# A change to a kernel

A Trainium2 kernel in raw Bass. Each change is traced through the code before it is run; then its result is given, and at the end why.

## The inputs

From the reference program:

~~~python
kernel_name = 'mk_perceiver_d1_seqx_r2_b2b66c'
~~~

The reference program's inputs, by name, type and shape:

~~~text
x: float32 [1, 256, 512]
ctx_1024: float32 [1, 25088, 512]
L0_xattn_Wq: float32 [512, 512]
L0_xattn_Wk: float32 [512, 512]
L0_xattn_Wv: float32 [512, 512]
L0_xattn_Wo: float32 [512, 512]
L0_attn_Wqk: float32 [512, 1024]
L0_attn_bqk: float32 [1024]
L0_attn_Wv: float32 [512, 512]
L0_attn_bv: float32 [512]
L0_attn_Wn: float32 [512, 16]
L0_attn_bn: float32 [16]
L0_attn_Wo: float32 [512, 512]
L0_attn_bo: float32 [512]
L0_ffn_w1_w: float32 [2048, 512]
L0_ffn_w1_s: float32 [2048]
L0_ffn_w2_w: float32 [2048, 512]
L0_ffn_w2_s: float32 [2048]
L0_ffn_h1_w: float32 [2048, 2048]
L0_ffn_h1_s: float32 [2048]
L0_ffn_h2_w: float32 [2048, 2048]
L0_ffn_h2_s: float32 [2048]
L0_ffn_w3_w: float32 [512, 2048]
L0_ffn_w3_s: float32 [512]
~~~

## The kernel

This version passes the check below. Parts that the changes do not touch are left out, as marked.

~~~python
from contextlib import ExitStack
import numpy as np
import concourse.bass as bass
from concourse import mybir
F32 = mybir.dt.float32
F32R = mybir.dt.float32r
I32 = mybir.dt.int32
BF16 = mybir.dt.bfloat16
ALU = mybir.AluOpType
ACT = mybir.ActivationFunctionType
P = 128
L = 256
E = 512
S = 25088
H = 16
D = E // H
HID = 2048
KE = E // P
KH = HID // P
LT = L // P
HG = P // D
G = H // HG
CH = 512
NC = S // CH
TC = CH // P
HE = E // 2
HS = CH // 2
EPS = 1e-5
UNIT = KH * P
assert NC * CH == S and G == TC == KE
def f32(ap):
    return ap.bitcast(F32)
class Chain:
    def __init__(self, engine, sem):
        self.engine, self.sem, self.n = engine, sem, 0
    def add(self, instruction):
        self.n += 1
        instruction.then_inc(self.sem, 1)
        return self.n
    def wait(self, n):
        self.engine.wait_ge(self.sem, n)
class Layernorm:
    def __init__(self, nc, dve, x, xn, stats, mv, chain, var_ready, sd_ready, done):
        self.nc, self.dve, self.x, self.xn, self.stats, self.mv = nc, dve, x, xn, stats, mv
        self.chain, self.var_ready, self.sd_ready, self.done = chain, var_ready, sd_ready, done
    def sums(self, a, at, part):
        self.chain.wait(self.chain.add(self.nc.vector.bn_stats(self.stats[:, part, :], self.x[:, a, at])))
    def variance(self, a, parts):
        self.nc.vector.bn_aggr(self.mv[:, a, 0:2], self.stats[:, parts, :]).then_inc(self.var_ready, 1)
    def moments(self, a):
        self.sums(a, slice(0, E), a)
        self.variance(a, a)
    def inverse(self, a):
        self.dve.wait_ge(self.sd_ready, self.done + a + 1)
        self.chain.wait(self.chain.add(self.nc.vector.reciprocal(self.mv[:, a, 3:4], self.mv[:, a, 2:3])))
    def normalised(self, a, at, xn_ready):
        mv = self.mv
        self.nc.vector.tensor_scalar(self.xn[:, a, at], self.x[:, a, at], mv[:, a, 0:1], mv[:, a, 3:4],
                                     ALU.subtract, ALU.mult).then_inc(xn_ready, 1)
def root(nc, act, keep, mv, var_ready, sd_ready, done, a):
    act.wait_ge(var_ready, done + a + 1)
    nc.scalar.activation(mv[:, a, 2:3], mv[:, a, 1:2], ACT.Sqrt, bias=keep["eps"][:]).then_inc(sd_ready, 1)
def table(nc, keep, function):
    one = keep["one"]
    keep["tables"] += 1
    nc.scalar.activation(one[:, keep["tables"]:keep["tables"] + 1], one[:, 0:1], function)
def keep_clock(nc, keep, to, n):
    zeros = keep["zeros"]
    for _ in range(n):
        nc.tensor.matmul(to, zeros[:, 0:P], zeros[:], start=True, stop=True, skip_group_check=True)
def cross_attention(nc, x, ctxT, wqT, wkT, wvT, woT, wqk, wv, bv, wo, w_all, biases, keep):
    ident, x1, qst, next_weights = keep["ident"], keep["x1"], keep["rows"][0], keep["weights"][1]
    with ExitStack() as stack:
        def sb(name, shape, dt=F32):
            return stack.enter_context(nc.sbuf_tensor(name, shape, dt))
        sem, block = keep["sem"], keep["block"]
        first_w = keep["weights"][0][:, :, :, :].rearrange("p a k n -> p (a k n)").rearrange(
            "p (i k h n) -> p i k h n", i=8, k=2, h=2)
        def gap(name, floats):
            sb(name, [P, floats])
        gap("before_x_combos", 64)
        xc = sb("x_combos", [P, 7, 2, 2, HS], F32R)
        gap("before_more_weights", 16)
        more_w = sb("more_weights", [P, 7, 2, 2, HE], F32R)
        wk, wv_c = [first_w[:, i] for i in range(7)], [more_w[:, i] for i in range(7)]
        raw, tmp = sb("ctx_raw", [P, KE, CH]), sb("x_sum", [P, 2, HS])
        gap("before_k_stack", 48)
        kst, kst_f32 = keep["two_types"](stack, "k_stack", [P, 2, 2, HG, 2, HS])
        parts_r, parts = keep["two_types"](stack, "parts", [P, 4, 2, HS])
        kc, vt = parts[:, 0:3], parts[:, 3]
        kr_hi, kr_lo = sb("k_rows_hi", [P, 2, 2, HS], F32R), sb("k_rows_lo", [P, 2, 2, HS], F32R)
        v_r, v = keep["two_types"](stack, "v", [P, 2, TC, E])
        probs = sb("probs", [P, RING_U, HG * L])
        stats, mv = sb("ln_stats", [P, LT, 6]), sb("ln_mv", [P, LT, 4])
# ... lines 95 to 97 left out
        def as_rows(ap):
            return ap.rearrange("p a b -> p (a b)").rearrange("p (k n) -> p k n", k=KE)
# ... lines 100 to 102 left out
        xn = probs[:, 5, :].rearrange("p (a n) -> p a n", a=LT)
        spare = kst_f32[:, 1, :, :, :, :].rearrange("p i j r n -> p (i j r n)")
        wk_sum = spare[:, 0:2048].rearrange("p (i k n) -> p i k n", i=4, k=2)
        xnT = spare[:, 2048:3072].rearrange("p (k l) -> p k l", k=KE)
        wv_sum = probs[:, 4:6, :].rearrange("p a b -> p (a b)").rearrange("p (i k n) -> p i k n", i=4, k=2)
        qr_hi, qr_lo = (parts_r[:, 2 * b:2 * b + 2, :, :].rearrange("p a r n -> p (a r n)") for b in range(2))
        def as_groups(rows):
            return f32(rows).rearrange("p (g l) -> p g l", g=G)
        w21 = v_r[:, 1, :, :].rearrange("p a n -> p (a n)").rearrange("p (w k b n) -> p w k b n", w=2, k=2, b=2)
        sc = [stack.enter_context(nc.psum_tensor(f"sc{i}", [P, HG * L], F32)) for i in range(2)]
        kp = stack.enter_context(nc.psum_tensor("kp", [P, CH], F32))
        vp = stack.enter_context(nc.psum_tensor("vp", [P, E], F32))
        acc = stack.enter_context(nc.psum_tensor("acc", [P, G, L], F32))
        k2, v2 = (p[:].rearrange("p (r n) -> p r n", r=2) for p in (kp, vp))
        k0 = (k2, sc[0][:, 0:CH].rearrange("p (r n) -> p r n", r=2), k2, k2)
        x_loaded, wq_loaded, wo_loaded = sem("x_loaded"), sem("wq_loaded"), sem("wox_loaded")
        wv_loaded, ctx_loaded = [sem(f"wv_loaded{i}") for i in range(2)], sem("ctx_loaded")
        wk_loaded, ctx0_loaded = [sem(f"wk_loaded{i}") for i in range(3)], [sem(f"ctx0_loaded{i}") for i in range(3)]
        ident_zero, const_ready, chain = sem("ident_zero"), sem("const_ready"), sem("dve_chain")
        var_ready, sd_ready, xn_ready = sem("var_ready"), sem("sd_ready"), sem("xn_ready")
        xnT_made, xnT_ready, q_made = sem("xnT_made"), sem("xnT_ready"), sem("q_made")
        one_ready, zeros_ready = sem("one_ready"), sem("zeros_ready")
        xn1_ready, xn1T_made, xn1T_ready = sem("xn1_ready"), sem("xn1T_made"), sem("xn1T_ready")
        bv_loaded, v1_made, v1_ready = sem("bv_loaded"), sem("v1_made"), sem("v1_ready")
        q_hi, q_lo, q_moved, q_stacked = sem("q_hi"), sem("q_lo"), sem("q_moved"), sem("q_stacked")
        wk_summed, wv_summed = sem("wk_summed"), sem("wv_summed")
        wk_hi, wv_hi, wk_ready, wv_ready = sem("wk_hi"), sem("wv_hi"), sem("wk_ready"), sem("wv_ready")
        x_step, x_hi, x_ready = sem("x_step"), sem("x_hi"), sem("x_ready")
        k_made, kt_saved, k11_hi, k11_lo = sem("k_made"), sem("kt_saved"), sem("k11_hi"), sem("k11_lo")
        k_sum, k_hi, k_lo = sem("k_sum"), sem("k_hi"), sem("k_lo")
        hi_moved, lo_moved = [sem(f"hi_moved{q}") for q in range(4)], [sem(f"lo_moved{q}") for q in range(4)]
        hi_twice = [sem(f"hi_twice{q}") for q in range(4)]
        x0_hi, x0_ready = sem("x0_hi"), sem("x0_ready")
        k0_made, v0_made, v0_saved = sem("k0_made"), sem("v0_made"), sem("v0_saved")
        v_made, vt_saved, v11_saved, v_sum = sem("v_made"), sem("vt_saved"), sem("v11_saved"), sem("v_sum")
        scores_ready, probs_ready, probs_used = sem("scores_ready"), sem("probs_ready"), sem("probs_used")
        piece_loaded = [sem(f"piece_loaded{i}") for i in range(2)]
        piece_used = sem("piece_used")
        o_saved, o_projected, x1_ready = sem("o_saved"), sem("o_projected"), sem("x1_ready")
        x_rows = x[0].rearrange("(a p) n -> p a n", p=P)
        SCALE = float(D) ** -0.5
        MOVED = HG * 16
        keep |= {"v_made": v_made, "v_sum": v_sum, "o_projected": o_projected, "v1_ready": v1_ready,
                 "xn1T_ready": xn1T_ready}
        def quarter(w, i, j):
            return w[:, 2 * j:2 * j + 2, HE * i:HE * (i + 1)]
        FIRST_W, COMBOS = ((0, 0), (0, 1), (1, 0), (1, 1)), (6, 3, 4, 7)
        def w_part(w, w_of, lower_left, s, n):
            if n <= 4:
                i, j = FIRST_W[n - 1]
                return quarter(w, i, j), (w_of[0], w_of[1], w21[:, lower_left], w_of[4])[n - 1]
            return s[:, n - 5], w_of[COMBOS[n - 5] - 1]
        X0 = ((0, 0, 1), (1, 0, 2), (0, 1, 6), (1, 1, 7))
        def x0_part(n):
            k, j, slot = X0[n - 1]
            return quarter(raw, j, k), xc[:, slot - 1]
        def x_source(r, i):
            b11, b12, b21, b22 = (quarter(r, j, k) for k in range(2) for j in range(2))
            return (b11, b21, tmp[:], b12, tmp[:], b11, b22)[i - 1]
        QUADRANT = ((0, 0), (1, 0), (1, 1), (0, 1))
        def v_at(par, q):
            i, j = QUADRANT[q]
            return v[:, par, 2 * j:2 * j + 2, HE * i:HE * (i + 1)]
        BY_HALF = [(t, g) for half, groups in enumerate(((0, 1, 2, 3), (2, 3, 0, 1))) for pair in (groups[:2], groups[2:])
                   for t in (2 * half, 2 * half + 1) for g in pair]
        GROUPS_DONE = (2, 3, 0, 1)
        N = TC * G
        PLACE = (4, 5, 2, 3, 6, 7, 8, 0, 1)
        def unit_of(par, n):
            return n + N * (1 - par)
        def place(par, n):
            return PLACE[unit_of(par, n) % RING_U]
        def weighed_of(par, n):
            u = unit_of(par, n)
            before = u - RING_U if u >= RING_U else max(w for w in range(2 * N) if w % RING_U == u) - 2 * N
            return before + 1 - N * (1 - par)
        SUMS = {3: ("t", 3), 4: ("t", 2), 5: ("t", 1), 6: (2, 2), 7: (3, 3)}
        K_PART = {"t": 0, 1: 0, 2: 2, 3: 1}
        LOOPED = (NC - 5) // 2 * 2
        assert LOOPED == UNITS and UNIT == TC * PIECE
        def chunks(engine, one):
            def flags(c):
                return c == 0, c + 1 < NC, c + 2 < NC, False
            one(0, 0, *flags(0))
            with engine.Fori(0, LOOPED // 2) as i:
                one(i * 2 + 1, 1, False, True, True, True)
                one(i * 2 + 2, 0, False, True, True, True)
            for c in range(LOOPED + 1, NC):
                one(c, c % 2, *flags(c))
        @block.sync
        def _(sp):
# ... lines 194 to 220 left out
            def stack_queries():
                to = f32(qst[:, :, :, :])
                sp.wait_ge(q_hi, 1)
                for j in range(HG):
                    sp.dma_start(to[0:D, j, :, :], as_groups(qr_hi)[D * j:D * (j + 1)]).then_inc(q_moved, 16)
                sp.wait_ge(q_moved, MOVED)
                sp.dma_start(to[D:2 * D], to[0:D]).then_inc(q_stacked, 16)
# ... lines 228 to 236 left out
            sp.dma_start(keep["bqk"][:], bqk).then_inc(keep["bias_loaded"], 16)
            sp.dma_start(keep["bn"][:], bn).then_inc(keep["bias_loaded"], 16)
            def one(c, par, first, k_next, split_next, looped):
                m = c + 1
                if k_next:
                    for q in range(4):
                        stack_rows(m, q, True)
            chunks(sp, one)
            sp.wait_ge(x_ready, 7 * (NC - 1))
            sp.dma_start(wo_sb[:], woT).then_inc(wo_loaded, 16)
            sp.wait_ge(k_made, (NC - 1) * 7)
            sp.dma_start(next_weights[:, 0, :, :], wv).then_inc(keep["wv_loaded"], 16)
            sp.dma_start(next_weights[:, 1, :, :], wqk[:, :, 0:E]).then_inc(keep["wqk_loaded"], 16)
            sp.dma_start(next_weights[:, 2, :, :], wqk[:, :, E:2 * E]).then_inc(keep["wqk_loaded"], 16)
            sp.dma_start(next_weights[:, 3, :, :], wo).then_inc(keep["wo_loaded"], 16)
            sp.dma_start(bias, bv.partition_broadcast(P)).then_inc(bv_loaded, 16)
        @block.gpsimd
        def _(pool):
            nc.gpsimd.memset(keep["eps"][:], EPS).then_inc(one_ready, 1)
            nc.gpsimd.memset(keep["one"][:, 0:1], 1.0).then_inc(one_ready, 1)
            nc.gpsimd.memset(zeros[:], 0.0).then_inc(zeros_ready, 1)
            nc.gpsimd.memset(bits[:], 0).then_inc(piece_used, 1)
            nc.gpsimd.memset(ident[:], 0.0).then_inc(ident_zero, 1)
            pool.wait_ge(ident_zero, 1)
            nc.gpsimd.affine_select(out=ident[:], in_=ident[:], compare_op=ALU.not_equal, fill=1.0,
                                    base=0, pattern=[[-1, P]], channel_multiplier=1).then_inc(const_ready, 1)
        @block.scalar
        def _(act):
            for k in range(2):
                nc.scalar.dma_start(quarter(raw, 0, k), quarter(ctxT[0], 0, k)).then_inc(ctx0_loaded[k], 16)
            act.wait_ge(one_ready, 2)
            table(nc, keep, ACT.Sqrt)
            def queries_from(a):
                act.wait_ge(xnT_made, a + 1)
                nc.scalar.activation(xnT[:, :, a * P:(a + 1) * P], sc[1][:, a * E:(a + 1) * E].rearrange(
                    "p (k l) -> p k l", k=KE), ACT.Copy).then_inc(xnT_ready, 1)
            def sigmoid(c, par, n, at, first):
                t, g = at
                act.wait_ge(scores_ready, c * (TC * G) + (n + 1))
                if not first:
                    act.wait_ge(probs_used, c * N + weighed_of(par, n))
                elif n >= RING_U:
                    act.wait_ge(probs_used, weighed_of(par, n))
                elif t == 0:
                    act.wait_ge(wv_ready if g >= 2 else wk_ready, 8)
                nc.scalar.activation(probs[:, place(par, n), :], sc[g % 2][:], ACT.Sigmoid).then_inc(probs_ready, 1)
            def k_part(m):
                act.wait_ge(k_made, (m - 1) * 7 + 1)
                nc.scalar.activation(kc[:, 0, :, :], k2, ACT.Copy).then_inc(kt_saved, 1)
            def v_part(m):
                act.wait_ge(v_made, (m - 1) * 7 + 1)
                nc.scalar.activation(vt[:], v2, ACT.Copy).then_inc(vt_saved, 1)
            def k_first(m, first=False):
                act.wait_ge(k_made, (m - 1) * 7 + 2)
                if not first:
                    act.wait_ge(hi_moved[2], m * MOVED)
                nc.scalar.activation(kr_hi[:, 0, :, :], k2, ACT.Copy).then_inc(k11_hi, 1)
            def v_first(m, par):
                act.wait_ge(v_made, (m - 1) * 7 + 2)
                nc.scalar.activation(v_at(par, 0), v2, ACT.Copy).then_inc(v11_saved, 1)
            def wk_round(n):
                if n <= 4:
                    act.wait_ge(wk_loaded[n - 1 if n <= 2 else 2], 16)
                else:
                    act.wait_ge(wk_summed, n - 4)
                source, to = w_part(wk_raw, wk, 0, wk_sum, n)
                nc.scalar.activation(to[:, :, 0, :], source, ACT.Copy).then_inc(wk_hi, 1)
            def wv_round(n):
                if n <= 4:
                    act.wait_ge(wv_loaded[FIRST_W[n - 1][0]], 16)
                else:
                    act.wait_ge(wv_summed, n - 4)
                source, to = w_part(wv_raw, wv_c, 1, wv_sum, n)
                nc.scalar.activation(to[:, :, 0, :], source, ACT.Copy).then_inc(wv_hi, 1)
            def x0_round(n):
                act.wait_ge(ctx0_loaded[n - 1 if n <= 2 else 2], 16)
                source, to = x0_part(n)
                nc.scalar.activation(to[:, :, 0, :], source, ACT.Copy).then_inc(x0_hi, 1)
            def k0_part(q):
                act.wait_ge(k0_made, q + 1)
                if q >= 2:
                    act.wait_ge(hi_moved[q - 2], MOVED)
                nc.scalar.activation(kr_hi[:, q % 2, :, :], k0[q], ACT.Copy).then_inc(k_hi if q else k11_hi, 1)
            def v0_part(q):
                act.wait_ge(v0_made, q + 1)
                nc.scalar.activation(v_at(0, q), v2, ACT.Copy).then_inc(v0_saved, 1)
# ... lines 323 to 361 left out
                def scan_piece(t):
                    act.wait_ge(piece_used, c * TC + (t - t % 2 - TC + 1))
                    nc.scalar.dma_start(piece[:, t % 2, :], w_all[c - 1][:, t * PIECE:(t + 1) * PIECE].bitcast(I32)
                                        ).then_inc(piece_loaded[t % 2], 16)
# ... lines 366 to 397 left out
        def _(dve):
# ... lines 399 to 413 left out
            def x_rest(n, i):
                dve.wait_ge(x_hi, n * 7 + i)
                nc.vector.tensor_tensor(xc[:, i - 1, :, 1, :], x_source(raw, i), f32(xc[:, i - 1, :, 0, :]),
                                        ALU.subtract).then_inc(x_ready, 1)
            def x_combo(m, i, first=False):
                if i == 1:
                    dve.wait_ge(ctx_loaded, m * 16)
                x_sums(m - 1, i)
                if not first:
                    dve.wait_ge(v_made, (m - 2) * 7 + i)
                elif i <= 2:
                    dve.wait_ge(v0_made, 2)
                elif i >= 6:
                    dve.wait_ge(v0_made, 4)
                nc.vector.tensor_copy(xc[:, i - 1, :, 0, :], x_source(raw, i)).then_inc(x_hi, 1)
                x_rest(m - 1, i)
            def wk_rest(n):
                dve.wait_ge(wk_hi, n)
                source, to = w_part(wk_raw, wk, 0, wk_sum, n)
                nc.vector.tensor_tensor(to[:, :, 1, :], source, f32(to[:, :, 0, :]), ALU.subtract).then_inc(wk_ready, 1)
            def wv_rest(n):
                dve.wait_ge(wv_hi, n)
                source, to = w_part(wv_raw, wv_c, 1, wv_sum, n)
                nc.vector.tensor_tensor(to[:, :, 1, :], source, f32(to[:, :, 0, :]), ALU.subtract).then_inc(wv_ready, 1)
            def w_sum(w, s, n, summed):
                if n == 1:
                    nc.vector.tensor_tensor(s[:, 0], quarter(w, 1, 0), quarter(w, 1, 1), ALU.add).then_inc(summed, 1)
                elif n == 2:
                    dve.wait_ge(summed, 1)
                    nc.vector.tensor_tensor(s[:, 1], s[:, 0], quarter(w, 0, 0), ALU.subtract).then_inc(summed, 1)
                elif n == 3:
                    nc.vector.tensor_tensor(s[:, 2], quarter(w, 0, 0), quarter(w, 1, 0), ALU.subtract).then_inc(summed, 1)
                else:
                    dve.wait_ge(summed, 2)
                    nc.vector.tensor_tensor(s[:, 3], quarter(w, 0, 1), s[:, 1], ALU.subtract).then_inc(summed, 1)
            def x0_rest(n):
                dve.wait_ge(x0_hi, n)
                source, to = x0_part(n)
                nc.vector.tensor_tensor(to[:, :, 1, :], source, f32(to[:, :, 0, :]), ALU.subtract).then_inc(x0_ready, 1)
            def k0_rest(q):
                if q:
                    dve.wait_ge(k_hi, q)
                else:
                    dve.wait_ge(k11_hi, 1)
                if q >= 2:
                    dve.wait_ge(lo_moved[q - 2], MOVED)
                nc.vector.tensor_tensor(kr_lo[:, q % 2, :, :], k0[q], f32(kr_hi[:, q % 2, :, :]),
                                        ALU.subtract).then_inc(k_lo if q else k11_lo, 1)
            def k_first_rest(m, first=False):
                dve.wait_ge(k11_hi, m + 1)
                if not first:
                    dve.wait_ge(lo_moved[2], m * MOVED)
                nc.vector.tensor_tensor(kr_lo[:, 0, :, :], k2, f32(kr_hi[:, 0, :, :]), ALU.subtract).then_inc(k11_lo, 1)
# ... lines 467 to 484 left out
            def k_rest(m, i):
                q = SUMS[i][1]
                to, at = kc[:, K_PART[q], :, :], q % 2
                dve.wait_ge(k_hi, m * 3 + (i - 4))
                nc.vector.tensor_tensor(kr_lo[:, at, :, :], to, f32(kr_hi[:, at, :, :]), ALU.subtract).then_inc(k_lo, 1)
            def v_summed(m, par, i):
                add, q = SUMS[i]
                dve.wait_ge(v_made, (m - 1) * 7 + i)
                nc.vector.tensor_tensor(v_at(par, q), vt[:] if add == "t" else v_at(par, add), v2,
                                        ALU.add).then_inc(v_sum, 1)
            def scanned(c, t):
                dve.wait_ge(piece_loaded[t % 2], c * (TC // 2 * 16) + (t // 2 + 1 - TC // 2) * 16)
                dve.wait_ge(piece_used, c * TC + (t - TC + 1))
                nc.vector.tensor_tensor(bits[:], bits[:], piece[:, t % 2, :], ALU.bitwise_or).then_inc(piece_used, 1)
# ... lines 499 to 531 left out
            wv_rest(8)
            x_combo(1, 1, True)
            x_combo(1, 2, True)
            k0_rest(3)
            for i in range(3, 6):
                x_combo(1, i, True)
            def one(c, par, first, k_next, split_next, looped):
                m = c + 1
# ... lines 540 to 570 left out
                nc.vector.tensor_copy(oT[:, g, :], acc[:, g, :]).then_inc(o_saved, 1)
            dve.wait_ge(x_loaded, 32)
            norm = Layernorm(nc, dve, x1, keep["xn"], stats, mv, own, var_ready, sd_ready, LT)
            for a, projected in enumerate((kp, vp)):
                dve.wait_ge(o_projected, a + 1)
                nc.vector.tensor_tensor(x1[:, a, :], x1[:, a, :], projected[:], ALU.add).then_inc(x1_ready, 1)
                dve.wait_ge(x1_ready, a + 1)
                norm.moments(a)
                norm.inverse(a)
                norm.normalised(a, slice(0, E), xn1_ready)
            dve.wait_ge(bv_loaded, 16)
            for a, made in enumerate((kp, vp)):
                dve.wait_ge(v1_made, a + 1)
                nc.vector.tensor_tensor(keep["v"][:, a, :], made[:], bias, ALU.add).then_inc(v1_ready, 1)
        @block.tensor
        def _(pe):
            pe.wait_ge(zeros_ready, 1)
            keep_clock(nc, keep, kp[:], 8)
            for b in range(G * L // 512):
                nc.tensor.matmul(acc[:, 2 * b:2 * b + 2, :], zeros[:, 0:P], zeros[:], start=True, stop=True,
                                 skip_group_check=True)
            def transposed(a):
                pe.wait_ge(xn_ready, a + 1)
                for k in range(KE):
                    last = nc.tensor.transpose(sc[1][:, a * E + k * P:a * E + (k + 1) * P],
                                               xn[:, a, k * P:(k + 1) * P], ident[:])
                last.then_inc(xnT_made, 1)
            TERMS = ((0, 0), (1, 0), (0, 1))
            FRESH = (1, 3, 6)
            def k_product(m, i, first=False, rows=(0, 1)):
                if rows[0] == 1:
                    pass
                elif i == 1 and first:
                    pe.wait_ge(k_lo, 3)
                elif i == 1:
                    pe.wait_ge(k_sum, (m - 1) * 5)
                elif i == 2:
                    pe.wait_ge(kt_saved, m)
                elif i == 3:
                    pe.wait_ge(k11_lo, m + 1)
                elif i > 3:
                    pe.wait_ge(k_sum, (m - 1) * 5 + (i - 3))
                for r in rows:
                    n = 0
                    for a, b in TERMS:
                        for k in range(2):
                            last = nc.tensor.matmul(k2[:, r, :], wk[i - 1][:, k, a, r * P:(r + 1) * P],
                                                    xc[:, i - 1, k, b, :], start=i in FRESH and r == 0 and n == 0,
                                                    stop=r == 1 and n == 5, skip_group_check=True)
                            n += 1
                if rows[-1] == 1:
                    last.then_inc(k_made, 1)
            def v_product(m, i, first=False, rows=(0, 1)):
                if rows[0] == 1:
                    pass
                elif i == 1 and first:
# ... lines 627 to 633 left out
                elif i > 3:
                    pe.wait_ge(v_sum, (m - 1) * 5 + (i - 3))
                for r in rows:
                    n = 0
                    for a, b in TERMS:
                        for k in range(2):
                            last = nc.tensor.matmul(v2[:, r, :], xc[:, i - 1, k, b, r * P:(r + 1) * P],
                                                    wv_c[i - 1][:, k, a, :], start=i in FRESH and r == 0 and n == 0,
                                                    stop=r == 1 and n == 5, skip_group_check=True)
                            n += 1
                if rows[-1] == 1:
                    last.then_inc(v_made, 1)
            def scores(c, n, order, free):
# ... lines 647 to 653 left out
                for j in range(HG):
                    last = nc.tensor.matmul(sc[g % 2][:, j * L:(j + 1) * L],
                                            kst[0:3 * D, t // 2, g // 2, j, g % 2, t % 2 * P:(t % 2 + 1) * P],
                                            qst[0:3 * D, j, g, :], start=True, stop=True)
                last.then_inc(scores_ready, 1)
            def weigh(c, par, units, order, first=False):
                for n in units:
# ... lines 661 to 671 left out
                    for j in range(HG):
                        h = g * HG + j
                        last = nc.tensor.matmul(acc[D * j:D * (j + 1), g, :], v[:, par, t, h * D:(h + 1) * D],
                                                probs[:, place(par, n), j * L:(j + 1) * L], start=False, stop=False,
                                                skip_group_check=True)
                    last.then_inc(probs_used, 1)
            W0 = (wk[0], wk[1], w21[:, 0], wk[4]), (wv_c[0], wv_c[1], w21[:, 1], wv_c[4])
            X0_OF = {0: (xc[:, X0[0][2] - 1], xc[:, X0[1][2] - 1]), 1: (xc[:, X0[2][2] - 1], xc[:, X0[3][2] - 1])}
            def k_block(q):
                i, half = QUADRANT[q]
                pe.wait_ge(x0_ready, 1 if q == 0 else 2 * half + 2)
                pe.wait_ge(wk_ready, 1 if q == 0 else 2 * i + 2)
                if q == 2:
                    pe.wait_ge(k11_lo, 1)
                elif q == 3:
                    pe.wait_ge(k_lo, 2)
                n = 0
                for h in range(2):
                    if q == 0 and h == 1:
                        pe.wait_ge(wk_ready, 2)
                        pe.wait_ge(x0_ready, 2)
                    w, x = W0[0][2 * i + h], X0_OF[half][h]
                    for r in range(2):
                        for a, b in TERMS:
                            for k in range(2):
                                last = nc.tensor.matmul(k0[q][:, r, :], w[:, k, a, r * P:(r + 1) * P], x[:, k, b, :],
                                                        start=n == 0, stop=n == 23, skip_group_check=True)
                                n += 1
                last.then_inc(k0_made, 1)
            def v_block(q):
                i, half = QUADRANT[q]
                pe.wait_ge(wv_ready, 2 * i + 2)
                if q:
                    pe.wait_ge(v0_saved, q)
                n = 0
                for h in range(2):
                    w, x = W0[1][2 * i + h], X0_OF[half][h]
                    for r in range(2):
                        for a, b in TERMS:
                            for k in range(2):
                                last = nc.tensor.matmul(v2[:, r, :], x[:, k, b, r * P:(r + 1) * P], w[:, k, a, :],
                                                        start=n == 0, stop=n == 23, skip_group_check=True)
                                n += 1
                last.then_inc(v0_made, 1)
            k_block(0)
            k_block(1)
            v_block(0)
            pe.wait_ge(const_ready, 1)
            for a in range(LT):
                transposed(a)
            v_block(1)
            pe.wait_ge(wq_loaded, 16)
            pe.wait_ge(xnT_ready, LT)
            pe.wait_ge(k_lo, 1)
            for g in range(G):
                for k in range(KE):
                    last = nc.tensor.matmul(sc[0][:, g * L:(g + 1) * L], wq_raw[:, k, g * P:(g + 1) * P],
                                            xnT[:, k, :], start=k == 0, stop=k == KE - 1)
            last.then_inc(q_made, 1)
            for q in range(2, 4):
                k_block(q)
                v_block(q)
            for ready in (wk_ready, wv_ready):
                pe.wait_ge(ready, 8)
            pe.wait_ge(q_moved, MOVED)
            pe.wait_ge(q_stacked, MOVED + 16)
            def one(c, par, first, k_next, split_next, looped):
                m = c + 1
                order = BY_HALF
                def unit(n):
                    scores(c, n, order, not (first and n < 2))
                def pair(p):
                    unit(2 * p)
                    unit(2 * p + 1)
                def keys(i, rows=(0, 1)):
                    if rows[0] == 0:
                        pe.wait_ge(x_ready, c * 7 + i)
                    k_product(m, i, first, rows)
                def values(i, rows=(0, 1)):
                    v_product(m, i, first, rows)
                def last_pair(p):
                    scores(m, 2 * p, order, True)
                    scores(m, 2 * p + 1, order, True)
                def ahead_of_last():
                    pair(0)
# ... lines 757 to 776 left out
                def last():
                    weigh(c, par, range(2), order)
                    pair(5)
                    weigh(c, par, range(2, 6), order)
                    pair(6)
                    weigh(c, par, range(6, 10), order)
                    pair(7)
                    weigh(c, par, range(10, N), order)
# ... lines 785 to 809 left out
                def couple(n):
                    unit(n)
                    unit(n + 1)
                def products(i):
                    keys(i)
                    values(i)
                def odd():
                    for i in range(1, 6):
                        couple(2 * i - 2)
                        products(i)
                    unit(10)
                    weigh(c, 1, range(11), order)
                    couple(11)
                    products(6)
                    couple(13)
                    products(7)
                    unit(15)
                    scores(m, 0, order, True)
                def even():
                    products(1)
# ... lines 830 to 855 left out
            def transpose_norm(a):
                pe.wait_ge(xn1_ready, a + 1)
                for k in range(KE):
                    last = nc.tensor.transpose(sc[0][:, a * E + k * P:a * E + (k + 1) * P],
                                               keep["xn"][:, a, k * P:(k + 1) * P], ident[:])
                last.then_inc(xn1T_made, 1)
            def v_self(a, to):
                pe.wait_ge(x1_ready, a + 1)
                pe.wait_ge(xn1T_ready, a + 1)
                for k in range(KE):
                    if a == 0 and k == KE - 1:
                        transpose_norm(1)
                    last = nc.tensor.matmul(to[:], keep["xnT"][:, k, a * P:(a + 1) * P], next_weights[:, 0, k, :],
                                            start=k == 0, stop=k == KE - 1)
                last.then_inc(v1_made, 1)
            for a, to in enumerate((kp, vp)):
                for n, g in enumerate(GROUPS_DONE):
                    if a == 1 and n == G - 1:
                        transpose_norm(0)
                    pe.wait_ge(o_saved, n + 1)
                    last = nc.tensor.matmul(to[:], oT[:, g, a * P:(a + 1) * P], wo_sb[:, g, :],
                                            start=n == 0, stop=n == G - 1)
                last.then_inc(o_projected, 1)
            pe.wait_ge(keep["wv_loaded"], 16)
            v_self(0, kp)
            v_self(1, vp)
def self_attention(nc, scales, s3, bo, w_all, keep):
    ident, x1, x2, x_hi, x_lo = keep["ident"], keep["x1"], keep["x2"], keep["x_hi"], keep["x_lo"]
    raw, raw_loaded, w_hi, w_lo = keep["raw"], keep["raw_loaded"], keep["w_hi"], keep["w_lo"]
    w_rounded, w_split = keep["w_rounded"], keep["w_split"]
    SW = L + P
    with ExitStack() as stack:
        def sb(name, shape, dt=F32):
            return stack.enter_context(nc.sbuf_tensor(name, shape, dt))
        sem, block = keep["sem"], keep["block"]
# ... lines 891 to 895 left out
        v = keep["v"]
        kT = keep["rows"][1][:, 3, :, :]
        xn = kT.rearrange("p g l -> p (g l)").rearrange("p (a n) -> p a n", a=LT)
        n_inv, heads, n_rows = sb("n_inv", [H, L]), sb("heads", [H, G, P]), sb("n_rows", [P, G, L])
# ... lines 900 to 903 left out
        qk_p = [stack.enter_context(nc.psum_tensor(f"qk_p{i}", [P, 2, L], F32)) for i in range(2)]
        st_p = stack.enter_context(nc.psum_tensor("st_p", [P, HG, 512], F32))
        xT_psum = stack.enter_context(nc.psum_tensor("xT_psum", [P, LT, E], F32))
        cx_p = xT_psum[:, :, :].rearrange("p a n -> p (a n)").rearrange("p (g l) -> p g l", g=G)
        rows_p, n_p = cx_p, st_p[0:H, 0, 0:L]
        def norm_of(a):
            return xT_psum[:, a, :].rearrange("p (k l) -> p k l", k=KE)
        HALVES = (slice(0, HE), slice(HE, E))
# ... lines 912 to 914 left out
        def x_part(x, n):
            return x[:, :, 0:P] if n == 0 else x[:, 2 * n - 2:2 * n, P:L]
# ... lines 917 to 930 left out
        def _(sp):
            sp.wait_ge(keep["v_sum"], (NC - 1) * 5)
            sp.dma_start(bo_sb[:], bo.partition_broadcast(P)).then_inc(bo_loaded, 16)
            sp.wait_ge(keep["v_made"], (NC - 1) * 7)
            for q in range(RING):
                sp.dma_start(raw[:, q, :], w_all[q]).then_inc(raw_loaded[q], 16)
            for i, s in enumerate(scales):
                sp.dma_start(keep["scales"][:, i, :], s).then_inc(keep["scales_loaded"], 16)
            sp.dma_start(keep["s3"][:], s3.partition_broadcast(P)).then_inc(keep["scales_loaded"], 16)
        @block.gpsimd
        def _(pool):
            pool.wait_ge(keep["o_projected"], LT)
            nc.gpsimd.memset(ones[:], 1.0).then_inc(ones_ready, 1)
            nc.gpsimd.memset(heads[:], 1.0).then_inc(heads_one, 1)
            nc.gpsimd.memset(mask[:], 1.0).then_inc(mask_one, 1)
            pool.wait_ge(heads_one, 1)
            nc.gpsimd.affine_select(out=heads[:], in_=heads[:], compare_op=ALU.is_ge, fill=0.0, base=0,
                                    pattern=[[P, G], [1, P]], channel_multiplier=-D).then_inc(heads_step, 1)
            pool.wait_ge(heads_step, 1)
            nc.gpsimd.affine_select(out=heads[:], in_=heads[:], compare_op=ALU.is_ge, fill=0.0, base=D - 1,
                                    pattern=[[-P, G], [-1, P]], channel_multiplier=D).then_inc(const_ready, 1)
            pool.wait_ge(mask_one, 1)
            for at in (0, L):
                nc.gpsimd.affine_select(out=mask[:, at:at + P], in_=mask[:, at:at + P], compare_op=ALU.is_ge,
                                        fill=0.0, base=0, pattern=[[1, P]],
                                        channel_multiplier=-1).then_inc(const_ready, 1)
# ... lines 957 to 981 left out
        def _(dve):
            dve.wait_ge(bias_loaded, 16 * 3)
            nc.vector.tensor_scalar_mul(bn_neg[:], bn_sb[:], -1.0).then_inc(bn_ready, 1)
            def keys(g):
                dve.wait_ge(q_ready, g + 1)
                nc.vector.tensor_scalar_add(kT[:, g, :], qk_p[g % 2][:, 1, :],
                                            bqk_sb[:, KE + g:KE + g + 1]).then_inc(k_ready, 1)
            def masked(g):
                dve.wait_ge(st_made, g + 1)
                nc.vector.tensor_tensor(st[:, g * HG:(g + 1) * HG, :], st_p[:, :, 0:SW],
                                        mask[:].unsqueeze(1).to_broadcast([P, HG, SW]), ALU.mult).then_inc(st_ready, 1)
            def weighed(g):
                dve.wait_ge(cx_made, g + 1)
                nc.vector.tensor_tensor(cT[:, g, :], cx_p[:, g, :], n_rows[:, g, :], ALU.mult).then_inc(cx_ready, 1)
            def w_rest(q):
                dve.wait_ge(w_rounded, q + 1)
                nc.vector.tensor_tensor(w_lo[:, q, :], raw[:, q, :], f32(w_hi[:, q, :]),
                                        ALU.subtract).then_inc(w_split, 1)
# ... lines 1000 to 1033 left out
            def summed(n, a, at):
                dve.wait_ge(out_made, n + 1)
                nc.vector.tensor_tensor(x2[:, a, at], out_p[n], x1[:, a, at], ALU.add).then_inc(x2_ready, 1)
                dve.wait_ge(x2_ready, n + 1)
                norm.sums(a, at, n)
# ... lines 1039 to 1049 left out
            for n in range(3):
                dve.wait_ge(x_rounded, n + 1)
                nc.vector.tensor_tensor(x_part(x_lo, n), xT_p[n], f32(x_part(x_hi, n)),
                                        ALU.subtract).then_inc(keep["x_split"], 1)
        @block.tensor
        def _(pe):
            pe.wait_ge(keep["wqk_loaded"], 32)
            def queries_keys(g):
                if g > 1:
                    pe.wait_ge(q_ready, g - 1)
                    pe.wait_ge(k_ready, g - 1)
                for b in range(2):
                    for k in range(KE):
                        last = nc.tensor.matmul(qk_p[g % 2][:, b, :], (wq_sb, wk_sb)[b][:, k, g * P:(g + 1) * P],
                                                xnT[:, k, :], start=k == 0, stop=k == KE - 1)
                last.then_inc(qk_made, 1)
            def scores(g):
# ... lines 1067 to 1073 left out
                for j in range(HG):
                    rows = slice(D * j, D * (j + 1))
                    nc.tensor.matmul(st_p[:, j, 0:L], kT[rows, g, 0:P], qT[rows, g, :], start=True, stop=True)
                    last = nc.tensor.matmul(st_p[:, j, L:SW], kT[rows, g, P:L], qT[rows, g, P:L],
                                            start=True, stop=True)
                last.then_inc(st_made, 1)
            def weigh(g):
                pe.wait_ge(st_ready, g + 1)
                if not g:
                    pe.wait_ge(rows_ready, 1)
                for s in range(LT):
                    for j in range(HG):
                        h = g * HG + j
                        last = nc.tensor.matmul(cx_p[D * j:D * (j + 1), g, s * P:L], v[:, s, h * D:(h + 1) * D],
                                                st[:, h, s * L:s * L + L - s * P], start=s == 0, stop=s == LT - 1)
                last.then_inc(cx_made, 1)
# ... lines 1090 to 1092 left out
            for k in range(KE):
                last = nc.tensor.matmul(n_p, wn_sb[:, k, :], xnT[:, k, :], start=k == 0, stop=k == KE - 1)
            last.then_inc(n_made, 1)
            queries_keys(1)
            pe.wait_ge(n_ready, 1)
            pe.wait_ge(const_ready, 1)
            for g in range(G):
                last = nc.tensor.matmul(rows_p[:, g, :], heads[:, g, :], n_inv[:], start=True, stop=True)
            last.then_inc(rows_made, 1)
            scores(0)
# ... lines 1103 to 1113 left out
            def project(n, groups):
                a, at = (0, slice(0, E)) if n == 0 else (1, HALVES[n - 1])
                for g in groups:
                    pe.wait_ge(cx_ready, g + 1)
                    last = nc.tensor.matmul(out_p[n], cT[:, g, a * P:(a + 1) * P], wo_sb[:, g, at],
                                            start=g == 0, stop=g == G - 1)
                if g == G - 1:
                    last.then_inc(out_made, 1)
# ... lines 1122 to 1127 left out
            pe.wait_ge(inexact_ready, 1)
            nc.tensor.matmul(st_p[0:1, 0, 0:1], inexact[:], ones[:], start=True, stop=True).then_inc(inexact_made, 1)
            project(0, (2, 3))
            project(1, (1, 2, 3))
            project(2, (1, 2, 3))
            keep_clock(nc, keep, st_p[:, 1, :], 4)
            def transpose_norm(n):
                a, slices = (0, range(KE)) if n == 0 else (1, range(2 * n - 2, 2 * n))
                if n == 0:
                    pe.wait_ge(xn_ready[0], 1)
                else:
                    pe.wait_ge(xn_ready[1], n)
                for k in slices:
                    last = nc.tensor.transpose(xT_p[n][:, k - slices[0], :], xn[:, a, k * P:(k + 1) * P], ident[:])
                last.then_inc(xT_made, 1)
            transpose_norm(0)
# ... lines 1144 to 1147 left out
UH = KH
U3 = KH // 4
RING = 4
AHEAD = 2
UNITS = U1 + 2 * UH + U3
PIECE = 512
LOW_BITS = 0xFFFF
RING_U = 9
FIRST = {1: 0, 2: U1, 3: U1 + UH, 4: U1 + 2 * UH}
TILE0 = {1: 0, 2: KH, 3: 2 * KH}
assert not any(n % RING for n in FIRST.values()) and U3 == RING
def units(engine, one):
    for i in range(U1 // RING):
        for q in range(RING):
            one(1, i, q)
    for layer in (2, 3):
        with engine.Fori(0, UH // RING) as i:
            for q in range(RING):
                one(layer, i, q)
    for q in range(RING):
        one(4, 0, q)
def mlp(nc, w_all, out, keep):
    x2, raw, raw_loaded = keep["x2"], keep["raw"], keep["raw_loaded"]
    w_hi, w_lo, w_rounded, w_split = keep["w_hi"], keep["w_lo"], keep["w_rounded"], keep["w_split"]
    with ExitStack() as stack:
        def sb(name, shape, dt=F32):
            return stack.enter_context(nc.sbuf_tensor(name, shape, dt))
        sem, block = keep["sem"], keep["block"]
        lent = [keep["weights"][0][:, 2 * i:2 * i + 2, :, :].rearrange("p a k n -> p (a k n)") for i in range(2)]
        h_hi0, h_lo0 = (w.rearrange("p (k l) -> p k l", k=KH) for w in lent)
        h_hi = [h_hi0, keep["rows"][0][:, :, :, :].rearrange("p j g l -> p (j g) l")]
        sb("before_h_lo1", [P, 112])
        h_lo = [h_lo0, sb("h_lo1", [P, KH, L], F32R)]
        hf, gate = sb("hf", [P, 2, L]), sb("gate", [P, 2, L])
        scale, s3_sb, y = keep["scales"], keep["s3"], sb("y", [P, LT, E])
        ps = [stack.enter_context(nc.psum_tensor(f"ps{i}", [P, 2, L], F32)) for i in range(4)]
        py = [stack.enter_context(nc.psum_tensor(f"py{i}", [P, E], F32)) for i in range(LT)]
# ... lines 1185 to 1190 left out
        def _(sp):
            def one(layer, i, q):
                if layer == 1 and i == 0:
                    return
                sp.wait_ge(w_split, i * RING + (FIRST[layer] + q - RING + 1))
                sp.dma_start(raw[:, q, :], w_all[i * RING + (FIRST[layer] + q)]).then_inc(raw_loaded[q], 16)
            units(sp, one)
            for a in range(LT):
                sp.wait_ge(y_ready, a + 1)
                sp.dma_start(out[0, a * P:(a + 1) * P, :], y[:, a, :]).then_inc(stored, 16)
            sp.wait_ge(stored, 16 * LT)
# ... lines 1202 to 1204 left out
            def w_round(layer, i, q):
                at = (q + AHEAD) % RING
                act.wait_ge(raw_loaded[at], i * 16 + 16 * (FIRST[layer] // RING + (q + AHEAD) // RING + 1))
                u = i * RING + (FIRST[layer] + q + AHEAD)
                if layer == 1 and u >= RING:
                    act.wait_ge(sums_ready, 2 * (u - RING + 1))
                elif layer > 1:
                    act.wait_ge(sums_ready, u + (U1 - RING + 1))
                nc.scalar.activation(w_hi[:, at, :], raw[:, at, :], ACT.Copy).then_inc(w_rounded, 1)
# ... lines 1214 to 1231 left out
        def _(dve):
            dve.wait_ge(scales_loaded, 16 * 5)
            def hidden(exact):
                def w_rest(layer, i, q):
                    at = (q + AHEAD) % RING
                    dve.wait_ge(w_rounded, i * RING + (FIRST[layer] + q + AHEAD + 1))
                    n = 1 if exact else UNIT
                    nc.vector.tensor_tensor(w_lo[:, at, 0:n], raw[:, at, 0:n], f32(w_hi[:, at, 0:n]),
                                            ALU.subtract).then_inc(w_split, 1)
                def h_split(n, o, slot, to):
                    nc.vector.tensor_copy(h_hi[to][:, bass.ds(o, 1), :], hf[:, slot:slot + 1, :]).then_inc(h_rounded, 1)
                    dve.wait_ge(h_rounded, n + 1)
                    nc.vector.tensor_tensor(h_lo[to][:, bass.ds(o, 1), :], hf[:, slot:slot + 1, :],
                                            f32(h_hi[to][:, bass.ds(o, 1), :]), ALU.subtract).then_inc(h_ready, 1)
# ... lines 1246 to 1270 left out
            with dve.If(count < 1):
                hidden(exact=True)
            with dve.Else():
                hidden(exact=False)
        @block.tensor
        def _(pe):
            def multiply(exact):
                def terms(w_hi, w_lo, x_hi, x_lo):
                    return ((w_hi, x_hi), (w_hi, x_lo)) if exact else ((w_hi, x_hi), (w_lo, x_hi), (w_hi, x_lo))
                passes = 2 if exact else 3
                pe.wait_ge(keep["x_split"], 3)
                def one(layer, i, q):
                    pe.wait_ge(w_split, i * RING + (FIRST[layer] + q + 1))
                    if layer == 1:
                        hi = w_hi[:, q, :].rearrange("p (w o k n) -> p w o k n", w=2, o=2, k=KE)
                        lo = w_lo[:, q, :].rearrange("p (w o k n) -> p w o k n", w=2, o=2, k=KE)
                        for o in range(2):
# ... lines 1288 to 1290 left out
                            for w in range(2):
                                m = 0
                                for wt, x in terms(hi, lo, keep["x_hi"], keep["x_lo"]):
                                    for k in (0, 2, 1, 3):
                                        last = nc.tensor.matmul(ps[n % 4][:, w, :], wt[:, w, o, k, :], x[:, k, :],
                                                                start=m == 0, stop=m == passes * KE - 1)
                                        m += 1
                            last.then_inc(sums_ready, 1)
                    elif layer < 4:
# ... lines 1300 to 1304 left out
                        for tiles in (range(KH - 2), range(KH - 2, KH)):
                            pe.wait_ge(h_ready, TILE0[layer] - KH + tiles.stop)
                            for wt, x in terms(hi, lo, h_hi[src], h_lo[src]):
                                for k in (*tiles[0::2], *tiles[1::2]):
                                    last = nc.tensor.matmul(ps[q][:, 0, :], wt[:, k, :], x[:, k, :],
                                                            start=m == 0, stop=m == passes * KH - 1)
                                    m += 1
                        last.then_inc(sums_ready, 1)
                    else:
# ... lines 1314 to 1316 left out
                        for a in range(LT):
                            rows = slice(a * P, (a + 1) * P)
                            m = 0
                            for wt, x in terms(hi, lo, h_hi[0], h_lo[0]):
                                for k in range(4):
                                    last = nc.tensor.matmul(py[a][:], x[:, 4 * q + k, rows], wt[:, k, :],
                                                            start=q == 0 and m == 0,
                                                            stop=q == U3 - 1 and m == passes * 4 - 1)
# ... lines 1325 to 1328 left out
            pe.wait_ge(keep["inexact_ready"], 1)
            count = nc.tensor.value_load(keep["any_inexact"][:], min_val=0, max_val=P)
            with pe.If(count < 1):
                multiply(exact=True)
            with pe.Else():
                multiply(exact=False)
def build(nc, x, ctxT, wqT, wkT, wvT, woT, wqk, bqk, wv, bv, wn, bn, wo, bo,
          w_all, s1, s2, sh1, sh2, s3, out):
    with ExitStack() as stack:
        def sb(name, shape, dt=F32):
            return stack.enter_context(nc.sbuf_tensor(name, shape, dt))
        def sem(name):
            return stack.enter_context(nc.semaphore(name))
        def two_types(stack, name, shape):
            with nc.sbuf_tensor(f"{name}_r", shape, F32R) as as_f32r:
                pass
            as_f32 = stack.enter_context(nc.sbuf_tensor(name, shape, F32))
            return as_f32r, as_f32
# ... lines 1347 to 1350 left out
                "sem": sem, "block": stack.enter_context(nc.Block())}
        rows = keep["rows"][1]
# ... lines 1353 to 1367 left out
def kernel(**inputs):
# ... lines 1369 to 1371 left out
    def rows_split(w):
        return w.reshape(-1, P, w.shape[1]).transpose(1, 0, 2)
    def out_tiles(w):
        return w.reshape(w.shape[0] // P, P, w.shape[1] // P, P).transpose(0, 3, 2, 1)
# ... lines 1376 to 1399 left out
    aps = [nc.dram_tensor(k, v.shape, mybir.dt.from_np(v.dtype), kind="ExternalInput").ap()
           for k, v in arrays.items()]
    out = nc.dram_tensor("out_dram", (1, L, E), F32, kind="ExternalOutput").ap()
# ... lines 1403 to 1406 left out
~~~

## The check

Each version is built for the chip and then run in the instruction-level simulator with its race detector on. The run must end, and the outputs must be finite and agree with the reference within bounds. A version can fail by a data race, a semaphore race, a deadlock, NaN or inf, wrong values, a read of memory that it has not written, or a refusal by the build. The simulator fills memory that was never written with NaN and refuses most reads of bytes that still belong to an earlier tile.

## Change 1, to the kernel above

~~~diff
--- before.py
+++ after.py
@@ -68,6 +68,11 @@
     zeros = keep["zeros"]
     for _ in range(n):
         nc.tensor.matmul(to, zeros[:, 0:P], zeros[:], start=True, stop=True, skip_group_check=True)
+def apart(nc, to, rows, offsets):
+    for n, offset in offsets:
+        for _ in range(n):
+            nc.tensor.matmul(to[:, 0:L], rows[:, 0:P], rows[:, P + offset // 4:P + offset // 4 + L],
+                             start=True, stop=True, skip_group_check=True)
 def cross_attention(nc, x, ctxT, wqT, wkT, wvT, woT, wqk, wv, bv, wo, w_all, biases, keep):
     ident, x1, qst, next_weights = keep["ident"], keep["x1"], keep["rows"][0], keep["weights"][1]
     with ExitStack() as stack:
@@ -121,7 +126,7 @@
         ident_zero, const_ready, chain = sem("ident_zero"), sem("const_ready"), sem("dve_chain")
         var_ready, sd_ready, xn_ready = sem("var_ready"), sem("sd_ready"), sem("xn_ready")
         xnT_made, xnT_ready, q_made = sem("xnT_made"), sem("xnT_ready"), sem("q_made")
-        one_ready, zeros_ready = sem("one_ready"), sem("zeros_ready")
+        one_ready, zeros_ready, rows_zero = sem("one_ready"), sem("zeros_ready"), sem("rows_zero")
         xn1_ready, xn1T_made, xn1T_ready = sem("xn1_ready"), sem("xn1T_made"), sem("xn1T_ready")
         bv_loaded, v1_made, v1_ready = sem("bv_loaded"), sem("v1_made"), sem("v1_ready")
         q_hi, q_lo, q_moved, q_stacked = sem("q_hi"), sem("q_lo"), sem("q_moved"), sem("q_stacked")
@@ -255,6 +260,7 @@
             nc.gpsimd.memset(keep["eps"][:], EPS).then_inc(one_ready, 1)
             nc.gpsimd.memset(keep["one"][:, 0:1], 1.0).then_inc(one_ready, 1)
             nc.gpsimd.memset(zeros[:], 0.0).then_inc(zeros_ready, 1)
+            nc.gpsimd.memset(v[:, 0, 0, :], 0.0).then_inc(rows_zero, 1)
             nc.gpsimd.memset(bits[:], 0).then_inc(piece_used, 1)
             nc.gpsimd.memset(ident[:], 0.0).then_inc(ident_zero, 1)
             pool.wait_ge(ident_zero, 1)
@@ -589,6 +595,8 @@
             for b in range(G * L // 512):
                 nc.tensor.matmul(acc[:, 2 * b:2 * b + 2, :], zeros[:, 0:P], zeros[:], start=True, stop=True,
                                  skip_group_check=True)
+            pe.wait_ge(rows_zero, 1)
+            apart(nc, vp, v_r[:, 0, 0, :], ((6, 128), (6, 256)))
             def transposed(a):
                 pe.wait_ge(xn_ready, a + 1)
                 for k in range(KE):
@@ -714,6 +722,7 @@
                                 n += 1
                 last.then_inc(v0_made, 1)
             k_block(0)
+            apart(nc, vp, v_r[:, 0, 0, :], ((5, 320), (5, 448)))
             k_block(1)
             v_block(0)
             pe.wait_ge(const_ready, 1)
~~~

### Trace

1. The diff, in order.
   - `apart(nc, to, rows, offsets)` is a new helper. It issues matmuls into `to[:, 0:L]`, stationary `rows[:, 0:P]`, moving `rows[:, P + offset//4 : P + offset//4 + L]`.
   - `rows_zero` is a new semaphore.
   - The pool queue gains a memset of `v[:, 0, 0, :]` that increments it.
   - The PE queue gains `pe.wait_ge(rows_zero, 1)` and 12 matmuls into `vp` before the queue's first real work.
   - After `k_block(0)` it gains 10 more matmuls into `vp`.

2. Shapes and bounds. `v_r` is `[P, 2, TC, E]`, so `v_r[:, 0, 0, :]` is 128 × 512. With L = 256:
   - offset 128 reads columns 160:416;
   - offset 256 reads 192:448;
   - offset 320 reads 208:464;
   - offset 448 reads 240:496.

   All stay under 512, and the stationary part is 0:128. The output `vp[:, 0:256]` is 1 KiB of one 2 KiB bank. Nothing runs outside its tensor.

3. Are the bytes written before the first read? `two_types` allocates the F32R tensor, closes it, then allocates the F32 one of the same shape, which puts `v_r` and `v` on the same bytes. The memset covers all 512 columns of `v[:, 0, 0, :]` and carries `.then_inc(rows_zero, 1)`. The increment sits on the producing instruction, and per the Trainium skill's GPSIMD reference a write completes when the data has landed in SBUF. The PE wait for 1 therefore orders all 22 reads. Zero bits are exact zeros in either dtype, so each product is 0.

4. Does reading under `v_r` what was written under `v` break something? The passing code writes `w21 = v_r[:, 1, ...]` under `v_r` and reads it there, while `v` serves `v_at` and `weigh`; the new read is the first printed one to cross names. By address the bytes are the memset's. A builder rule that an F32R operand must have a rounding producer would see `v_r`, whose printed writers are the F32R-typed rounds into `w21`; the F32 memset belongs to `v`. Nothing printed shows a refusal, but this is the one point that rests on the builder. Both operands share a dtype, and TensorE reads SBUF and writes fp32 PSUM, so the instruction is otherwise legal.

5. Does anyone overwrite these bytes while PE reads? The first printed writer is `v0_part(0)` on ACT, to `v_at(0, 0) = v[:, 0, 0:2, 0:256]`, after `act.wait_ge(v0_made, 1)`. That increment is on the last matmul of `v_block(0)`, issued after both `apart` calls. The Trainium skill's TensorE page states that matmuls complete in program order, so all 22 reads are over. `v0_part(1)` takes columns 256:512 and waits for `v0_made` 2, later still.

6. Could an early load share `v[:, 0, 0, :]`? The definitions of `wk_raw`, `wv_raw` and `wq_raw` are left out. The printed waits bear on it: `wq_raw` is read after `v_block(0)` and `v_block(1)`, when ACT may already have written both halves of that row, and `v_block(0)` waits for only `wv_ready` 2 while rounds 3 and 4 still read `wv_raw`. Such sharing would already collide with `v0_part`. For `wk_raw`, `sigmoid` guards early slots 0 and 1 by `wk_ready` 8, which points to `probs`, as slots 2 and 3 guarded by `wv_ready` do for `wv_raw`. The left-out lines cannot be confirmed, but the waits fit no overlap.

7. PSUM. Before `v_block(0)` nothing printed reads `vp`: its first reader is `v0_part(0)`. `k_block(0)` uses `kp` and `k_block(1)` uses `sc[0]`. So only TensorE touches the `vp` bank, in queue order, with one full-array tile.
   Does the leftover `has_written` state harm `v_block(0)`? Its first matmul has `start=n == 0`; the PSUM page says this clears the whole bank on all four quadrants. Row half r = 1 then overwrites and accumulates as before. Each `apart` matmul has `start=True, stop=True`, and leaves no open sum.

8. Waiting cycles. The pool's memset comes after four-line unconditional memsets and before `pool.wait_ge(ident_zero, 1)`, so it needs no PE progress. `rows_zero` has one increment and one wait. `zeros_ready` and `const_ready` keep their counts. The semaphore total grows by one, and no allocation grows.

9. Weighing. The riskiest access is the F32R read of `v_r[:, 0, 0, :]` after a memset under `v`. It is closed in time by `pe.wait_ge(rows_zero, 1)` and against overwriting by `act.wait_ge(v0_made, q + 1)`. The remaining doubt is a build refusal over the two names. The forecast is that the version passes, with the output values unchanged.

Verdict before the run: it passes the check (chance of passing: 80 in 100).

### Result

The version read memory that it had not written, or went out of bounds.

~~~text
RuntimeError: Attempt to read data for sbuf tensor v_r (id: 32) accessed memory that's potentially conflicting with
  - v (line 1354, 
~~~

## Trying a fix

The message names a read through `v_r` of bytes that conflict with `v`. Its line 1354 belongs to `v`: it is the `as_f32` allocation in `two_types`; the rest is cut. The added memset writes `v[:, 0, 0, :]`, then, after `rows_zero`, the first `apart` reads the same bytes as `v_r[:, 0, 0, :]`. Step 4 raised the two names but looked for a build refusal and let the shared address settle the rest. The passing code writes and reads `w21` under `v_r` alone. A repair has to give memset and matmuls one tensor name. Reading through `v` does so with F32 operands on both sides, as `weigh` already has; moving the memset to `v_r` would need an F32R memset, which no printed line uses. The `apart` call after `k_block(0)` has the same slip.

~~~diff
--- before.py
+++ after.py
@@ -597,5 +597,5 @@
                                  skip_group_check=True)
             pe.wait_ge(rows_zero, 1)
-            apart(nc, vp, v_r[:, 0, 0, :], ((6, 128), (6, 256)))
+            apart(nc, vp, v[:, 0, 0, :], ((6, 128), (6, 256)))
             def transposed(a):
                 pe.wait_ge(xn_ready, a + 1)
@@ -723,5 +723,5 @@
                 last.then_inc(v0_made, 1)
             k_block(0)
-            apart(nc, vp, v_r[:, 0, 0, :], ((5, 320), (5, 448)))
+            apart(nc, vp, v[:, 0, 0, :], ((5, 320), (5, 448)))
             k_block(1)
             v_block(0)
~~~

All 22 matmuls now read `v`, the tensor that the memset wrote, so the conflict between names goes. Widths, bytes, counts and waits are unchanged, and F32 products of zeros stay zero. `v0_part` still writes only after `v0_made`. The remaining risk is a left-out load or view that shares row 0 of `v`, or another conflict in the cut part of the message; the waits make that unlikely. Chance of passing: 88 in 100.

The patched version passed the check.

The pass bears out the clash of handles, though it was not run on a chip. Bytes, waits and order stay as they were, so the patch mainly quiets the simulator's bookkeeping. It gives up the F32R matmuls: all 22 now take F32 operands. The try says that a memset under `v_r` "would need an F32R memset"; `return ap.bitcast(F32)` shows that an F32 view of it exists.

## Why change 1 failed

For this simulator, bytes have in most reads, these matmuls' included, to be read under the tensor that last wrote them; equal addresses and a correct semaphore do not suffice there. The rule comes from the check's refusal and from the message. Both handles may serve the same bytes in turn: the passing code writes and reads `w21` in `v_r[:, 1]`, and later `v_at(1, q)` writes and `weigh` reads those bytes as `v`. There the printed reads follow writes under their own handle; the new matmuls read under `v_r` what the memset had just written under `v`.

On a chip no harm is likely (not run): by the Trainium skill's SBUF page an operand is a start address with steps and counts, and the wait orders the write before the reads.

The trace in hindsight. Step 4 saw that "the new read is the first printed one to cross names", then closed with "By address the bytes are the memset's" and turned the doubt into a build rule on rounding producers. Step 3 likewise asked only whether the addresses were written. Neither tested the stated refusal of bytes that "still belong to an earlier tile" against the two handles.

Step 8 counts "four-line unconditional memsets" before the new one; there are three, on `eps`, `one` and `zeros`. Step 9 named the right access as riskiest but closed it with waits, which order accesses and say nothing about ownership. The matmul counts (12 and 10), the column ranges and the bank argument stand. The patched version keeps them and changes the operands' handle and dtype.

To carry over. When a change adds a read of a region allocated under two handles, check that the last write before it goes through the same handle; for most reads a semaphore and equal addresses do not satisfy the simulator. If only the dtype has to differ, a bitcast keeps the handle.
